# A change to a kernel

A Trainium2 kernel in Tile for eight cores. Each change is traced through the code before it is run; then its result is given, and at the end why.

## The inputs

From the reference program:

~~~python
kernel_name = 'mk_conv_preact_d2_conv_nchw128_r2_985831'
~~~

The reference program's inputs, by name, type and shape, before any split over the cores:

~~~text
x: bfloat16 [16, 64, 64, 64]
L0_conv_w_in: bfloat16 [128, 64]
L0_conv_b_in: bfloat16 [128]
L0_conv_kg_w1: bfloat16 [128, 128]
L0_conv_kg_b1: bfloat16 [128]
L0_conv_kg_w2: bfloat16 [1152, 128]
L0_conv_kg_b2: bfloat16 [1152]
L0_conv_w_out: bfloat16 [64, 128]
L0_conv_b_out: bfloat16 [64]
L1_conv_w_off: bfloat16 [18, 64, 3, 3]
L1_conv_b_off: bfloat16 [18]
L1_conv_w_mask: bfloat16 [9, 64, 3, 3]
L1_conv_b_mask: bfloat16 [9]
L1_conv_w_def: bfloat16 [64, 64, 3, 3]
L1_conv_w_1x1: bfloat16 [64, 91, 1, 1]
L1_conv_b_1x1: bfloat16 [64]
L1_conv_bn_gamma: bfloat16 [64]
L1_conv_bn_beta: bfloat16 [64]
L1_conv_bn_mean: bfloat16 [64]
L1_conv_bn_var: bfloat16 [64]
~~~

## The kernel

This version passes the check below.

~~~python
import contextlib
import numpy as np
import ml_dtypes
import concourse.bass as bass
import concourse.tile as tile
from concourse import mybir
BF = mybir.dt.bfloat16
F32 = mybir.dt.float32
U16 = mybir.dt.uint16
ACT = mybir.ActivationFunctionType
OP = mybir.AluOpType
RNG = 5
MAGIC = 12582912.0
PX = 4096
RING = 6
def input_shard_spec():
    return {"x": (("core_a", "core_b", "hbm"), None, None, None)}
def _first_group(a, ti):
    return (2 * a + ti - 1 - RNG) // 6
def _groups(a, ti):
    lo, hi = 2 * a + ti - 1 - RNG, 2 * a + ti + RNG
    g0 = _first_group(a, ti)
    return [(n, g0 + n) for n in range(3) if 0 <= g0 + n <= 10 and 6 * (g0 + n) <= hi and 6 * (g0 + n) + 5 >= lo]
def _last_group(qd):
    qd = min(qd, 7)
    return max(g for i in range(4) for ti in range(3) for _, g in _groups(4 * qd + i, ti))
def _consts():
    p = np.arange(128)
    bf = ml_dtypes.bfloat16
    ident = np.eye(128)
    sa = np.zeros((32, 128))
    sb = np.zeros((32, 128))
    for lane in range(128):
        b, r, q = lane // 64, lane // 32 % 2, lane % 32
        base = 12 * b + 6 * r
        for hl in range(2):
            sa[base + hl, lane] = 2.0 * (1 + q)
            sb[base + hl, lane] = 2.0 * (1 - q)
            w = 2 if q else 4
            sa[base + w + hl, lane] = -2.0
            sb[base + w + hl, lane] = 2.0
    sa = np.tile(sa, (4, 1))
    sb = np.tile(sb, (4, 1))
    wpk = np.zeros((128, 32))
    for i in range(128):
        wpk[i, (127 - i) // 4] = 16.0 ** ((127 - i) % 4)
    perm = np.zeros((128, 27))
    for t in range(9):
        perm[2 * t, t] = 0.5
        perm[2 * t + 1, 9 + t] = 1.0
        perm[18 + t, 18 + t] = 1.0
    cor = np.zeros((128, 256))
    for t in range(9):
        oob = np.zeros((64, 64))
        for y in range(64):
            for x in range(64):
                oob[y, x] = not (0 <= y + t // 3 - 1 < 64 and 0 <= x + t % 3 - 1 < 64)
        c = np.zeros(256)
        cc = oob[:, [0, 63]].copy()
        cc[0] = 0
        cc[63] = 0
        c[0:128] = -cc.reshape(-1)
        c[128:192] = -oob[0]
        c[192:256] = -oob[63]
        cor[t] = cor[64 + t] = c
    cb = np.concatenate([ident, sa, sb, wpk, perm, cor], axis=1).astype(bf)
    pair = np.where((p[:, None] // 2) == (p[None, :] // 2), 0.5, 0.0)
    a = np.arange(32)
    k = np.arange(9)
    yb = (2 * a[None, :, None] + (p[:, None, None] >= 64) + (k // 3)[None, None, :] - 1) * 0.5 - 0.5
    xb = (p[:, None] % 64) + (k % 3)[None, :] - 1.0
    pg = np.zeros((128, 1))
    for c in range(108):
        pg[c] = 8 * 4369.0 * (c // 6 % 2)
    cf = np.concatenate([pair, yb.reshape(128, -1), xb, pg], axis=1).astype(np.float32)
    cn = np.zeros((3, 32, 9))
    for n in range(3):
        for aa in range(32):
            for kk in range(9):
                cn[n, aa, kk] = 3 * (_first_group(aa, kk // 3) + n) - 1
    cn = np.broadcast_to(cn.reshape(1, -1), (128, 864)).astype(bf)
    return cb, cf, np.ascontiguousarray(cn)
def kernel(tc, ins, outs):
    _body(tc, ins, outs, False)
def _body(tc, ins, outs, solo):
    nc = tc.nc
    pe, dve, act, pool, sp = nc.tensor, nc.vector, nc.scalar, nc.gpsimd, nc.sync
    cb_np, cf_np, cn_np = _consts()
    cb_d = nc.inline_tensor(cb_np, name="c_bf")
    cf_d = nc.inline_tensor(cf_np, name="c_f32")
    cn_d = nc.inline_tensor(cn_np, name="c_cn")
    far_d = nc.dram_tensor("far_tags_scratch", [8, 2, 108, 128], U16)
    tags_d = nc.dram_tensor("tags_scratch", [8, 2, 108, 128], U16)
    pid = None if solo else {e.engine: e.partition_id() for e in (pool, sp)}
    of = outs[0][:, :, :, :].rearrange("b c h w -> (b c) (h w)")
    gat = None if solo else [nc.dram_tensor(f"gathered{q}", [128, 8, 512], BF) for q in range(8)]
    es = contextlib.ExitStack()
    with tc.manual_schedule(engines={mybir.EngineType.PE, mybir.EngineType.Activation, mybir.EngineType.DVE}), es:
        cst = es.enter_context(tc.sbuf_pool(name="cst", bufs=1))
        X1 = cst.tile([128, PX], F32, name="X1")
        G1S = cst.tile([128, 66, 64], BF, name="G1S")
        CB = cst.tile([128, cb_np.shape[1]], BF, name="CB")
        CF = cst.tile([128, cf_np.shape[1]], F32, name="CF")
        CN = cst.tile([128, 3, 288], BF, name="CN")
        ident = CB[:, 0:128]
        SA = CB[:, 128:256]
        SB = CB[:, 256:384]
        WPK = CB[:, 384:416]
        PERM = CB[0:27, 416:443]
        COR = CB[:, 443:699]
        PAIR = CF[:, 0:128]
        YB = CF[:, 128:416].rearrange("p (a k) -> p a k", a=32)
        XB = CF[:, 416:425]
        PG = CF[0:108, 425:426]
        ONE = cst.tile([128, 1], F32, name="ONE")
        NRNG = cst.tile([128, 1], F32, name="NRNG")
        warm_act = cst.tile([128, 1], F32, name="warm_act")
        WD = cst.tile([128, 2, 576], BF, name="WD")
        WOM = cst.tile([128, 64], BF, name="WOM")
        B54 = cst.tile([128, 54], F32, name="B54")
        EB = cst.tile([128, 32, 2, 64], BF, name="EB")
        OFF = cst.tile([128, 32, 2, 27], F32, name="OFF")
        M = cst.tile([128, 32, 9, 2], F32, name="M")
        TG = [[cst.tile([128, 27, 4, 32], U16, name=f"TG{b}_{s}") for s in range(2)] for b in range(2)]
        RTs = [cst.tile([128, 8, 3, 128], BF, name=f"RT{s}") for s in range(2)]
        ZB = [cst.tile([128, 2, 4, 576], BF, name=f"Z{s}") for s in range(RING)]
        G02 = [ZB[RING - 2 + e][:].rearrange("p b s f -> p (b s f)")[:, 0:4224].rearrange("p (h w) -> p h w", w=64) for e in range(2)]
        with tc.sbuf_pool(name="s1", bufs=1) as s1:
            ps1_cm = tc.psum_pool(name="ps1", bufs=2)
            ps1 = ps1_cm.__enter__()
            def stp(shape, dt, nm):
                return ps1.tile(shape, dt, name=nm, tag="setup")
            X = s1.tile([128, PX], BF, name="X")
            xf = ins["x"][:, :, :, :].rearrange("b c h w -> (b c) (h w)")
            for i in range(4):
                (sp if i % 2 == 0 else act).dma_start(out=X[:, i * 1024:(i + 1) * 1024], in_=xf[:, i * 1024:(i + 1) * 1024])
            sp.dma_start(out=CB[:], in_=cb_d[:, :])
            WI = s1.tile([128, 2, 64], BF, name="WI")
            act.dma_start(out=WI[:, 0, :], in_=ins["L0_conv_w_in"][:, :])
            act.dma_start(out=WI[:, 1, :], in_=ins["L0_conv_w_in"][:, :])
            KW1 = s1.tile([128, 128], BF, name="KW1")
            sp.dma_start(out=KW1[:], in_=ins["L0_conv_kg_w1"][:, :])
            KW2 = s1.tile([128, 9, 128], BF, name="KW2")
            act.dma_start(out=KW2[:], in_=ins["L0_conv_kg_w2"][:, :].rearrange("(c t) h -> c t h", t=9))
            sp.dma_start(out=CF[:], in_=cf_d[:, :])
            cols_b = s1.tile([128, 4], BF, name="cols_b")
            cols = s1.tile([128, 4], F32, name="cols")
            sp.dma_start(out=cols_b[:, 0:1], in_=ins["L0_conv_b_in"][:].unsqueeze(1))
            act.dma_start(out=cols_b[:, 1:2], in_=ins["L0_conv_kg_b1"][:].unsqueeze(1))
            for b in range(2):
                pool.dma_start(out=cols_b[64 * b:64 * b + 64, 2:3], in_=ins["L0_conv_b_out"][:].unsqueeze(1))
            B2 = s1.tile([1, 1152], BF, name="B2")
            sp.dma_start(out=B2[:], in_=ins["L0_conv_kg_b2"][:].unsqueeze(0))
            binr = s1.tile([128, 128], BF, name="binr")
            act.dma_start(out=binr[:], in_=ins["L0_conv_b_in"][:].partition_broadcast(128))
            WOT0 = s1.tile([64, 128], BF, name="WOT0")
            pool.dma_start(out=WOT0[:], in_=ins["L0_conv_w_out"][:, :])
            W27r = s1.tile([27, 576], BF, name="W27r")
            pool.dma_start(out=W27r[0:18, :], in_=ins["L1_conv_w_off"][:, :, :, :].rearrange("k c i j -> k (c i j)"))
            pool.dma_start(out=W27r[18:27, :], in_=ins["L1_conv_w_mask"][:, :, :, :].rearrange("k c i j -> k (c i j)"))
            b27c = s1.tile([27, 1], BF, name="b27c")
            pool.dma_start(out=b27c[0:18, :], in_=ins["L1_conv_b_off"][:].unsqueeze(1))
            pool.dma_start(out=b27c[18:27, :], in_=ins["L1_conv_b_mask"][:].unsqueeze(1))
            W1 = s1.tile([64, 91], BF, name="W1")
            pool.dma_start(out=W1[:], in_=ins["L1_conv_w_1x1"][:, :, :, :].rearrange("o i a b -> o (i a b)"))
            WDF = s1.tile([64, 576], BF, name="WDF")
            pool.dma_start(out=WDF[:], in_=ins["L1_conv_w_def"][:, :, :, :].rearrange("o c i j -> o (c i j)"))
            bnb = s1.tile([64, 5], BF, name="bnb")
            for i, nm in enumerate(["gamma", "beta", "mean", "var"]):
                pool.dma_start(out=bnb[:, i:i + 1], in_=ins["L1_conv_bn_" + nm][:].unsqueeze(1))
            pool.dma_start(out=bnb[:, 4:5], in_=ins["L1_conv_b_1x1"][:].unsqueeze(1))
            pool.dma_start(out=CN[:], in_=cn_d[:, :].rearrange("p (n a) -> p n a", n=3))
            ones = s1.tile([1, 128], BF, name="ones")
            ones9 = s1.tile([128, 1], BF, name="ones9")
            nhalf = s1.tile([128, 1], F32, name="nhalf")
            XP = s1.tile([128, 66, 66], BF, name="XP")
            W27 = s1.tile([128, 9, 54], BF, name="W27")
            W1s = s1.tile([64, 192], BF, name="W1s")
            mxn = s1.tile([128, 2], F32, name="mxn")
            dve.memset(nhalf[:], -0.5)
            dve.memset(ONE[:], 1.0)
            dve.memset(NRNG[:], -RNG / 2)
            dve.memset(ones[:], 1.0)
            dve.memset(ones9[:], 1.0)
            dve.memset(mxn[:], 0.0)
            for e in (0, 65):
                dve.memset(XP[:, e, :], 0.0)
                dve.memset(XP[:, :, e:e + 1], 0.0)
                dve.memset(G1S[:, e, :], 0.0)
                for g in G02:
                    dve.memset(g[:, e, :], 0.0)
            dve.memset(G02[0][:, :, 0:1], 0.0)
            dve.memset(G02[1][:, :, 63:64], 0.0)
            pool.memset(W27[:], 0.0)
            pool.memset(W1s[:], 0.0)
            for b in range(2):
                pool.memset(WD[64 * (1 - b):64 * (1 - b) + 64, b, :], 0.0)
            def warm(n):
                wt = ps1.tile([128, 256], F32, name="warm", tag="wo")
                for _ in range(n):
                    pe.matmul(wt[:], lhsT=ident, rhs=CB[:, 0:256], start=True, stop=True)
            def gn_stats(st, nm):
                mv = s1.tile([128, 2], F32, name=nm + "mv")
                dve.bn_aggr(mv[:], st[:].rearrange("p a b -> p (a b)"))
                dve.scalar_tensor_tensor(mv[:, 1:2], mv[:, 0:1], mv[:, 0:1], mv[:, 1:2], op0=OP.mult, op1=OP.add)
                pp = stp([128, 2], F32, nm + "pp")
                pe.matmul(pp[:], lhsT=PAIR, rhs=mv[:], start=True, stop=True)
                warm(25 if nm == "g1" else 20)
                gm = s1.tile([128, 4], F32, name=nm + "gm")
                dve.tensor_copy(gm[:, 0:2], pp[:])
                dve.scalar_tensor_tensor(gm[:, 2:3], gm[:, 0:1], gm[:, 0:1], gm[:, 1:2], op0=OP.mult, op1=OP.subtract)
                dve.tensor_scalar(gm[:, 2:3], gm[:, 2:3], -1.0, 0.0, op0=OP.mult, op1=OP.max)
                dve.tensor_scalar(gm[:, 2:3], gm[:, 2:3], 1e-5, None, op0=OP.add)
                pool.tensor_tensor(gm[:, 2:3], gm[:, 2:3], nhalf[:], op=OP.pow)
                dve.scalar_tensor_tensor(gm[:, 3:4], gm[:, 0:1], -1.0, gm[:, 2:3], op0=OP.mult, op1=OP.mult)
                return mv, gm
            st1 = s1.tile([128, 8, 6], F32, name="st1")
            for i in range(8):
                dve.bn_stats(st1[:, i, :], X[:, 512 * i:512 * i + 512])
            warm(7)
            w_inT = s1.tile([128, 128], F32, name="w_inT")
            t0 = stp([128, 128], BF, "t0")
            pe.transpose(t0[:], WI[:].rearrange("p a b -> p (a b)"), ident)
            act.copy(w_inT[:], t0[:])
            w1T = s1.tile([128, 128], F32, name="w1T")
            t1 = stp([128, 128], BF, "t1")
            pe.transpose(t1[:], KW1[:], ident)
            act.copy(w1T[:], t1[:])
            w2T = s1.tile([128, 9, 128], BF, name="w2T")
            for h in range(2):
                n = 5 - h
                t3 = stp([128, n, 128], BF, "t3")
                for i in range(n):
                    pe.transpose(t3[:, i, :], KW2[:, 5 * h + i, :], ident)
                act.copy(w2T[:, 5 * h:5 * h + n, :], t3[:])
            warm(4)
            w_outT = s1.tile([128, 64], BF, name="w_outT")
            t2 = stp([128, 64], BF, "t2")
            pe.transpose(t2[:], WOT0[:], ident[0:64, 0:64])
            act.copy(w_outT[:], t2[:])
            pool.tensor_copy(cols[:, 0:3], cols_b[:, 0:3])
            bo2 = cols[:, 2:3]
            mv1, gm1 = gn_stats(st1, "g1")
            for b in range(2):
                h = slice(64 * b, 64 * b + 64)
                dve.tensor_scalar(mxn[h, b:b + 1], mv1[h, 0:1], gm1[h, 2:3], gm1[h, 3:4], op0=OP.mult, op1=OP.add)
            for i in range(4):
                dst = XP[:, 1 + 16 * i:17 + 16 * i, 1:65]
                src = X[:, 1024 * i:1024 * i + 1024].rearrange("p (h w) -> p h w", w=64)
                act.activation(dst, src, ACT.Identity, scale=gm1[:, 2:3], bias=gm1[:, 3:4])
            pl = stp([128, 2], F32, "pl")
            pe.matmul(pl[:], lhsT=w_inT[:], rhs=mxn[:], start=True, stop=True)
            pooled = s1.tile([128, 2], F32, name="pooled")
            dve.tensor_scalar(pooled[:], pl[:], cols[:, 0:1], None, op0=OP.add)
            warm(5)
            hp = stp([128, 2], F32, "hp")
            pe.matmul(hp[:], lhsT=w1T[:], rhs=pooled[:], start=True, stop=True)
            hc = s1.tile([128, 2], F32, name="hc")
            dve.tensor_scalar(hc[:], hp[:], cols[:, 1:2], 0.0, op0=OP.add, op1=OP.max)
            warm(6)
            HB = s1.tile([128, 2, 2, 64], BF, name="HB")
            hcb = hc[:].unsqueeze(2).to_broadcast([128, 2, 64])
            dve.tensor_copy(HB[:, 0], hcb)
            dve.tensor_tensor(HB[:, 1], hcb, HB[:, 0], op=OP.subtract)
            Mt = s1.tile([128, 9, 128], BF, name="Mt")
            KBr = s1.tile([128, 9, 128], BF, name="KBr")
            KB = s1.tile([128, 128], BF, name="KB")
            b2v = B2[:].rearrange("p (c t) -> p t c", t=9)
            kps = []
            for i in range(3):
                kp = ps1.tile([128, 3, 128], F32, name="kp", tag=f"y{i % 2}")
                for hl in range(2):
                    pe.matmul(kp[:], lhsT=HB[:, hl].rearrange("p b c -> p (b c)"), rhs=w2T[:, 3 * i:3 * i + 3, :], start=hl == 0, stop=False)
                pe.matmul(kp[:], lhsT=ones[:], rhs=b2v[:, 3 * i:3 * i + 3, :], start=False, stop=True)
                dve.tensor_tensor(Mt[:, 3 * i:3 * i + 3, :], kp[:], w_inT[:].unsqueeze(1).to_broadcast([128, 3, 128]), op=OP.mult)
                kps.append(kp)
            for i in range(3):
                dve.tensor_tensor(KBr[:, 3 * i:3 * i + 3, :], kps[i][:], binr[:].unsqueeze(1).to_broadcast([128, 3, 128]), op=OP.mult)
            for b in range(2):
                sp.dma_start(out=KB[64 * b:64 * b + 9, :], in_=KBr[64 * b:64 * b + 1, :, :])
            mb = s1.tile([128, 2], F32, name="mb")
            st2 = s1.tile([128, 8, 6], F32, name="st2")
            ysl = {}
            def conv(ch):
                ys = [ps1.tile([128, 8, 64], F32, name=f"y{b}", tag=f"y{b}") for b in range(2)]
                for t in range(9):
                    ti, tj = divmod(t, 3)
                    for b in range(2):
                        pe.matmul(ys[b][:], lhsT=Mt[64 * b:64 * b + 64, t, :],
                                  rhs=XP[64 * b:64 * b + 64, 8 * ch + ti:8 * ch + ti + 8, tj:tj + 64], start=t == 0, stop=False)
                if ch == 0:
                    for b in range(2):
                        mp = stp([128, 1], F32, "mp")
                        pe.matmul(mp[:], lhsT=KB[64 * b:64 * b + 9, :], rhs=ones9[64 * b:64 * b + 9, :], start=True, stop=True)
                        dve.tensor_copy(mb[:, b:b + 1], mp[:])
                for b in range(2):
                    kb, rows = KB[64 * b:64 * b + 9, :], slice(64 * b, 64 * b + 9)
                    for e in range(2):
                        if ch == 7 * e:
                            pe.matmul(ys[b][:, 7 * e, :], lhsT=kb, rhs=COR[rows, 128 + 64 * e:192 + 64 * e], start=False, stop=False)
                    pe.matmul(ys[b][:, :, 0:64:63], lhsT=kb, rhs=COR[rows, 16 * ch:16 * ch + 16], start=False, stop=True)
                hms = []
                for b in range(2):
                    hm = s1.tile([128, 512], BF, name="hm", bufs=4)
                    act.activation(hm[:], ys[b][:].rearrange("p a c -> p (a c)"), ACT.Mish, bias=mb[:, b:b + 1])
                    hms.append(hm)
                ysl[ch] = hms
            def proj(ch):
                op_ = ps1.tile([128, 512], F32, name="wo", tag="wo")
                for b in range(2):
                    pe.matmul(op_[64 * b:64 * b + 64, :], lhsT=w_outT[:], rhs=ysl[ch][b][:], start=True, stop=True)
                xs = X1[:, 512 * ch:512 * ch + 512]
                dve.scalar_tensor_tensor(xs, op_[:], bo2, X[:, 512 * ch:512 * ch + 512], op0=OP.add, op1=OP.add)
                dve.bn_stats(st2[:, ch, :], xs)
            bn = s1.tile([64, 8], F32, name="bn")
            W1aT = s1.tile([64, 64], BF, name="W1aT")
            bcol = s1.tile([64, 128], BF, name="bcol")
            ebs = s1.tile([128, 64], BF, name="ebs")
            wdv = WDF[:].rearrange("o (c t) -> o t c", t=9)
            def wprep0():
                pool.tensor_copy(bn[:, 0:5], bnb[:])
                pool.tensor_scalar(bn[:, 5:6], bn[:, 3:4], 1e-5, None, op0=OP.add)
                pool.tensor_tensor(bn[:, 5:6], bn[:, 5:6], nhalf[0:64, :], op=OP.pow)
                pool.tensor_tensor(bn[:, 5:6], bn[:, 5:6], bn[:, 0:1], op=OP.mult)
                pool.tensor_tensor(bn[:, 6:7], bn[:, 4:5], bn[:, 2:3], op=OP.subtract)
                pool.tensor_tensor(bn[:, 6:7], bn[:, 6:7], bn[:, 5:6], op=OP.mult)
                pool.tensor_tensor(bn[:, 6:7], bn[:, 6:7], bn[:, 1:2], op=OP.add)
                pool.tensor_tensor(bn[:, 7:8], bn[:, 5:6], bn[:, 5:6], op=OP.add)
                pool.tensor_copy(bcol[:], bn[:, 6:7].to_broadcast([64, 128]))
                bbc = s1.tile([27, 128], BF, name="bbc")
                pool.tensor_copy(bbc[:], b27c[:].to_broadcast([27, 128]))
                w27p = stp([128, 9, 27], F32, "w27p")
                w27v = W27r[:].rearrange("o (c t) -> o t c", t=9)
                for b in range(2):
                    for t in range(9):
                        pe.matmul(w27p[64 * b:64 * b + 64, t, :], lhsT=w27v[:, t, :], rhs=PERM, start=True, stop=True)
                b54p = stp([128, 27], F32, "b54p")
                pe.matmul(b54p[:], lhsT=bbc[:], rhs=PERM, start=True, stop=True)
                for b in range(2):
                    act.copy(W27[64 * b:64 * b + 64, :, 27 * b:27 * b + 27], w27p[64 * b:64 * b + 64])
                    act.copy(B54[:, 27 * b:27 * b + 27], b54p[:])
                act.activation(W1s[:, 0:64], W1[:, 0:64], ACT.Copy, scale=bn[:, 5:6])
                act.activation(W1s[:, 160:169], W1[:, 64:82:2], ACT.Copy, scale=bn[:, 7:8])
                act.activation(W1s[:, 169:178], W1[:, 65:82:2], ACT.Copy, scale=bn[:, 5:6])
                act.activation(W1s[:, 178:187], W1[:, 82:91], ACT.Copy, scale=bn[:, 5:6])
            def wprep1():
                t5 = stp([128, 2, 64], BF, "t5")
                pe.transpose(t5[0:64, 0, :], W1s[:, 0:64], ident[0:64, 0:64])
                pe.transpose(t5[:, 1, :], W1s[:, 64:192], ident[0:64, 0:64])
                act.copy(W1aT[:], t5[0:64, 0, :])
                act.copy(WOM[:], t5[:, 1, :])
                ebp = stp([128, 64], F32, "ebp")
                pe.matmul(ebp[:], lhsT=bcol[:], rhs=ident[0:64, 0:64], start=True, stop=True)
                act.copy(ebs[:], ebp[:])
                pool.tensor_copy(EB[:].rearrange("p a b o -> p (a b) o"), ebs[:].unsqueeze(1).to_broadcast([128, 64, 64]))
            def wprep2():
                for k0, k1 in ((0, 5), (5, 9)):
                    wp = stp([128, k1 - k0, 64], F32, "wp")
                    for k in range(k0, k1):
                        for b in range(2):
                            pe.matmul(wp[64 * b:64 * b + 64, k - k0, :], lhsT=wdv[:, k, :], rhs=W1aT[:], start=True, stop=True)
                    for b in range(2):
                        h = slice(64 * b, 64 * b + 64)
                        act.copy(WD[h, b, 64 * k0:64 * k1], wp[h].rearrange("p k o -> p (k o)"))
            def zeros():
                for s in range(RING - 2):
                    pool.memset(ZB[s][:, :, 0, :], 0.0)
                for s in range(2):
                    pool.memset(RTs[s][:], 0.0)
                    for b in range(2):
                        pool.memset(TG[b][s][64 * (1 - b):64 * (1 - b) + 64], 0)
            fillers = {1: [zeros], 2: [wprep0], 4: [wprep1], 5: [wprep2]}
            conv(0)
            for ch in range(8):
                if ch < 7:
                    conv(ch + 1)
                for u in fillers.get(ch, []):
                    u()
                proj(ch)
            warm(18)
            _, gm2 = gn_stats(st2, "g2")
            ps1_cm.__exit__(None, None, None)
            ps_o = es.enter_context(tc.psum_pool(name="ps_o", bufs=2, reuse_waits="tile"))
            ps_m = es.enter_context(tc.psum_pool(name="ps_m", bufs=4, reuse_waits="tile"))
            ps_b = es.enter_context(tc.psum_pool(name="ps_b", bufs=2, reuse_waits="tile"))
            cuts = [0, 17, 33, 49, 64]
            sc, bi = gm2[:, 2:3], gm2[:, 3:4]
            x1v = X1[:].rearrange("p (h w) -> p h w", w=64)
            def apply(i):
                src, r = x1v[:, cuts[i]:cuts[i + 1]], slice(1 + cuts[i], 1 + cuts[i + 1])
                act.activation(G1S[:, r, :], src, ACT.Identity, scale=sc, bias=bi)
                dve.tensor_scalar(G02[0][:, r, 1:64], src[:, :, 0:63], sc, bi, op0=OP.mult, op1=OP.add)
                (pool if i >= 1 else dve).tensor_scalar(G02[1][:, r, 0:63], src[:, :, 1:64], sc, bi, op0=OP.mult, op1=OP.add)
            shifted = [G02[0], G1S[:], G02[1]]
            opts = {}
            def off_mm(c):
                opts[c] = opt = (ps_b if c < 2 else ps_o).tile([128, 8, 54], F32, name="opt", tag="pb" if c < 2 else "O")
                for i in range(8):
                    a = 8 * c + i
                    for t in range(9):
                        ti, tj = divmod(t, 3)
                        pe.matmul(opt[:, i, :], lhsT=shifted[tj][:, 2 * a + ti:2 * a + ti + 2, :],
                                  rhs=W27[:, t, :], start=t == 0, stop=t == 8)
            def off_evac(c):
                oc = OFF[:, 8 * c:8 * c + 8]
                dve.tensor_tensor(oc.rearrange("p a b k -> p a (b k)"), opts[c][:], B54[:].unsqueeze(1).to_broadcast([128, 8, 54]), op=OP.add)
            def off_mask(c):
                oc = OFF[:, 8 * c:8 * c + 8]
                act.activation(M[:, 8 * c:8 * c + 8], oc[:, :, :, 18:27].rearrange("p a b k -> p a k b"), ACT.Sigmoid)
            evac_n = [0]
            early = [True]
            def evac(out, in_):
                evac_n[0] += 1
                if not early[0] and evac_n[0] % 3 == 0:
                    dve.tensor_copy(out, in_)
                else:
                    act.copy(out, in_)
            def zgen_units(g, slot=None):
                zb = ZB[g % RING if slot is None else slot]
                def unit(sl, h, b):
                    def run():
                        j = 3 * g + sl
                        zp = ps_m.tile([128, 288], F32, name="zp", tag="m")
                        pe.matmul(zp[:], lhsT=G1S[:, 1 + 2 * j:3 + 2 * j, :],
                                  rhs=WD[:, b, 288 * h:288 * h + 288], start=True, stop=True)
                        evac(zb[:, b][:, 1 + sl, 288 * h:288 * h + 288], zp[:])
                    return run
                def zero(sl):
                    def run():
                        for b in range(2):
                            pool.memset(zb[:, b][:, 1 + sl, :], 0.0)
                    return run
                us = []
                for sl in range(3):
                    if 3 * g + sl >= 32:
                        us.append(zero(sl))
                    else:
                        us += [unit(sl, h, b) for h in range(2) for b in range(2)]
                return us
            zs, later = [], []
            for g in range(_last_group(0) + 1):
                for at, u in enumerate(zgen_units(g)):
                    (zs if at % 4 < 2 else later).append(u)
            def zpop(k):
                for u in zs[:k]:
                    u()
                del zs[:k]
            for c in range(4):
                apply(c)
            for c in range(4):
                off_mm(c)
                zpop((0, 4, 6, 3)[c])
        s2 = es.enter_context(tc.sbuf_pool(name="s2", bufs=1, reuse_waits="tile"))
        off_evac(0)
        chunks = [(0, 1), (1, 1), (2, 2), (4, 2), (6, 2)]
        chunk_of = {q: (i, q - q0) for i, (q0, nq) in enumerate(chunks) for q in range(q0, q0 + nq)}
        def prep_units(c, far=None):
            q0, nq = chunks[c] if far is None else (c, 1)
            a0, na = 4 * q0, 4 * nq
            F = 18 * na
            oc = OFF[:, a0:a0 + na]
            mc = M[:, a0:a0 + na].rearrange("p a k b -> p (a k b)")
            RT = RTs[c % 2 if far is None else 1][:, 0:na]
            first = c < 2 or far is not None
            groups = CN[:, :, 9 * a0:9 * a0 + 9 * na] if far is None else far[:]
            td = tags_d if far is None else far_d
            def t_(name, shape, dt=F32):
                return s2.tile([128] + shape, dt, name=name, tag=f"{name}{nq}" if far is None else f"far_{name}", bufs=2 if first and far is None else 1)
            V = {}
            def akb(t):
                return t.rearrange("p (a k b) -> p a k b", a=na, k=9)
            def u_y():
                z, f = t_("z", [F]), t_("f", [F])
                j = t_("j", [2, F], BF)
                dve.tensor_tensor(akb(z[:]), oc[:, :, :, 0:9].rearrange("p a b k -> p a k b"),
                                  YB[:, a0:a0 + na].unsqueeze(3).to_broadcast([128, na, 9, 2]), op=OP.add)
                dve.tensor_scalar(f[:], z[:], MAGIC, MAGIC, op0=OP.add, op1=OP.subtract)
                dve.tensor_tensor(z[:], z[:], f[:], op=OP.subtract)
                dve.scalar_tensor_tensor(j[:, 0], z[:], 0.0, f[:], op0=OP.is_ge, op1=OP.add)
                dve.tensor_copy(j[:, 1], f[:])
                V.update(z=z, j=j)
            def u_w():
                z, VW = V["z"], t_("VW", [F, 2, 3])
                dve.scalar_tensor_tensor(z[:], z[:], -1.0, z[:], op0=OP.mult, op1=OP.max)
                dve.tensor_tensor(VW[:, :, 0, 0], z[:], mc, op=OP.mult)
                dve.scalar_tensor_tensor(VW[:, :, 1, 0], mc, 0.5, VW[:, :, 0, 0], op0=OP.mult, op1=OP.subtract)
                V.update(VW=VW)
            def u_x():
                xc, H4, fx = t_("xc", [F]), t_("H4", [F, 2], BF), t_("fx", [F, 2])
                dve.tensor_tensor(akb(xc[:]), oc[:, :, :, 9:18].rearrange("p a b k -> p a k b"),
                                  XB.unsqueeze(1).unsqueeze(3).to_broadcast([128, na, 9, 2]), op=OP.add)
                for v in range(2):
                    dve.tensor_scalar(H4[:, :, v], xc[:], 32.0 - v, 4.0, op0=OP.is_ge, op1=OP.mult)
                V.update(fx=fx, H4=H4, xc=xc)
            def u_vw():
                VW, fx = V["VW"], V["fx"]
                dve.scalar_tensor_tensor(fx[:], V["H4"][:], -8.0, V["xc"][:].unsqueeze(2).to_broadcast([128, F, 2]), op0=OP.mult, op1=OP.add)
                dve.tensor_tensor(VW[:, :, :, 1:3], VW[:, :, :, 0:1].to_broadcast([128, F, 2, 2]),
                                  fx[:].unsqueeze(2).to_broadcast([128, F, 2, 2]), op=OP.mult)
            def rt(hl):
                return RT.rearrange("p a j (g q) -> p (a j) g q", g=4)[:, :, 0:3, hl:24:2]
            def vwv():
                return V["VW"][:].rearrange("p (a j g b) r i -> p (a j) g (b r i)", a=na, j=3, g=3, b=2)
            def u_hi():
                act.copy(rt(0), vwv())
            def u_om():
                act.copy(RT[:, :, 0:2, 96:114], oc[:, :, :, 0:18])
                act.copy(RT[:, :, 0:2, 114:123], M[:, a0:a0 + na].rearrange("p a k b -> p a b k"))
            def u_lo():
                (dve if first else pool).tensor_tensor(rt(1), vwv(), rt(0), op=OP.subtract)
            def u_t1():
                t1 = t_("t1", [2, 3, 9 * na, 2], BF)
                for r in range(2):
                    (dve if first else pool).tensor_tensor(
                        t1[:, r], V["j"][:, r].rearrange("p (ak b) -> p ak b", b=2).unsqueeze(1).to_broadcast([128, 3, 9 * na, 2]),
                        groups.unsqueeze(3).to_broadcast([128, 3, 9 * na, 2]), op=OP.subtract)
                V.update(t1=t1)
            def u_t2():
                t1, t2 = V["t1"], t_("t2", [2, 3, 9 * na, 2], BF)
                f1 = t1[:].rearrange("p r n c b -> p (r n c b)")
                dve.tensor_scalar(f1, f1, 0.0, None, op0=OP.max)
                dve.scalar_tensor_tensor(t2[:].rearrange("p r n c b -> p (r n c b)"), f1, 3.0, f1, op0=OP.is_le, op1=OP.mult)
                V.update(t2=t2, T=t_("T", [2, 9 * na, 2, 2, 3], BF))
            def u_T(r, v):
                def run():
                    eng = pool if (r, v) in (((0, 0),) if first else ((0, 0), (0, 1), (1, 0))) else dve
                    eng.tensor_tensor(V["T"][:, :, :, r, v, :].rearrange("p b c n -> p c b n"),
                                      V["t2"][:, r].rearrange("p n c b -> p c b n"),
                                      V["H4"][:, :, v].rearrange("p (c b) -> p c b", b=2).unsqueeze(3).to_broadcast([128, 9 * na, 2, 3]), op=OP.add)
                return run
            def u_tag():
                tp = ps_m.tile([108, 2, na, 32], F32, name="tp", tag="m")
                T = V["T"][:].rearrange("p b (a k) r v n -> p b a (k r v n)", k=9)
                for b in range(2):
                    for i in range(na):
                        pe.matmul(tp[:, b, i, :], lhsT=T[:, b, i], rhs=WPK, start=True, stop=True)
                tgs = s2.tile([108, 2, nq, 128], U16, name="tgs", tag=f"tgs{nq}" if far is None else "far_tgs", bufs=2 if far is None else 1)
                act.activation(tgs[:].rearrange("p b q e -> p (b q e)"), tp[:].rearrange("p b a e -> p (b a e)"), ACT.Identity, bias=PG)
                for b in range(2):
                    sp.dma_start(out=td[q0:q0 + nq, b].rearrange("q p e -> p q e"), in_=tgs[:, b])
            Ts = [u_T(r, v) for r in range(2) for v in range(2)]
            return [u_y, u_x, u_t1, u_t2] + Ts + [u_w, u_vw, u_hi, u_om, u_lo, u_tag]
        Rt = {}
        def tag_loads(qd, far=False):
            slot, td = (1, far_d) if far else (qd % 2, tags_d)
            for x0, x1, v in ((1, 32, 0), (0, 1, 1)):
                for b in range(2):
                    tg = TG[b][slot]
                    for r in range(2):
                        src = td[qd, b].rearrange("(k r v n) e -> r v k (n e)", k=9, r=2, v=2)
                        lo = 64 * b + 32 * r
                        sp.dma_start(out=tg[lo + x0:lo + x1].rearrange("p (k n) t e -> p k (n t e)", k=9),
                                     in_=src[r, v].partition_broadcast(x1 - x0))
        def r_units(qd, far=False):
            rt_, at = (RTs[1], 0) if far else (RTs[chunk_of[qd][0] % 2], 4 * chunk_of[qd][1])
            def unit(j):
                def run():
                    if j == 0:
                        Rt[qd] = s2.tile([128, 3, 512], BF, name="R", tag="far_R" if far else "R", bufs=1 if far else 2)
                    rp = ps_m.tile([128, 4, 128], BF, name="rp", tag="m")
                    for i in range(4):
                        pe.transpose(rp[:, i, :], rt_[:, at + i, j, :], ident)
                    evac(Rt[qd][:, j, :], rp[:].rearrange("p a b -> p (a b)"))
                return run
            return [unit(j) for j in range(3)]
        Ot, Ss, pas, pbs = {}, {}, {}, {}
        def init_o(qd):
            Ot[qd] = O = ps_o.tile([128, 4, 2, 64], F32, name="O", tag="O")
            pe.matmul(O[:], lhsT=ident, rhs=EB[:, 4 * qd:4 * qd + 4], start=True, stop=False)
            for b in range(2):
                for i in range(4):
                    pe.matmul(O[:, i, b, :], lhsT=Rt[qd][96:128, b, 128 * i:128 * i + 128], rhs=WOM[96:128, :], start=False, stop=False)
        steps = [(qd, k) for qd in range(8) for k in range(9)]
        def do_pa(s):
            qd, k = steps[s]
            j, g = divmod(k, 3)
            pas[s] = ps_m.tile([128, 512], F32, name="pa", tag="m")
            pe.matmul(pas[s][:], lhsT=SA[32 * g:32 * g + 32, :], rhs=Rt[qd][32 * g:32 * g + 32, j, :], start=True, stop=True)
        def do_pb(s):
            qd, k = steps[s]
            j, g = divmod(k, 3)
            pbs[s] = ps_b.tile([128, 512], F32, name="pb", tag="pb")
            pe.matmul(pbs[s][:], lhsT=SB[32 * g:32 * g + 32, :], rhs=Rt[qd][32 * g:32 * g + 32, j, :], start=True, stop=True)
        def pair_ab(s):
            for i in range(s, s + 2):
                do_pa(i)
            for i in range(s, s + 2):
                do_pb(i)
            for i in range(s, s + 2):
                do_s(i)
        def do_s(s):
            sa_ = s2.tile([128, 512], BF, name="sa_", tag="sa_", bufs=3)
            S = s2.tile([128, 512], BF, name="S", tag="S", bufs=6)
            act.activation(sa_[:], pas.pop(s)[:], ACT.Relu)
            dve.scalar_tensor_tensor(S[:], pbs.pop(s)[:], 0.0, sa_[:], op0=OP.max, op1=OP.min)
            Ss[s] = S
        def sparse(s, i0, i1):
            qd, k = steps[s]
            S, O = Ss[s], Ot[qd]
            for i in range(i0, i1):
                gl = _groups(4 * qd + i, k // 3)
                for b in range(2):
                    for gi, (n, gg) in enumerate(gl):
                        last = k == 8 and i == 3 and b == 1 and gi == len(gl) - 1
                        pe.matmul_sparse(O[:, i, b, :], lhsT=S[:, 128 * i:128 * i + 128], tags=TG[b][qd % 2][:, 3 * k + n, i, :],
                                         rhs=ZB[gg % RING][:, b][:, :, 64 * k:64 * k + 64], start=False, stop=last)
        def far_flag():
            big = s2.tile([128, 32, 2, 9], BF, name="big")
            hit = s2.tile([128, 2], F32, name="hit")
            dy = OFF[:, :, :, 0:9]
            for e, sign in enumerate((1.0, -1.0)):
                act.activation(big[:], dy, ACT.Relu, scale=sign, bias=NRNG[:], accum_out=hit[:, e:e + 1])
            cnt = ps_m.tile([1, 1], F32, name="cnt", tag="m")
            for e in range(2):
                pe.matmul(cnt[:], lhsT=hit[:, e:e + 1], rhs=ONE[:], start=e == 0, stop=e == 1)
            flag = s2.tile([1, 1], F32, name="flag")
            act.copy(flag[:], cnt[:])
            return flag[:].bitcast(mybir.dt.int32)
        def far_pass(kept):
            far = s2.tile([128, 3, 36], BF, name="far")
            for sl in range(3):
                pool.memset(ZB[3 + sl][:, :, 0, :], 0.0)
            for m in range(4):
                for n in range(3):
                    dve.memset(far[:, n, :], float(3 * (3 * m + n) - 1))
                    if 3 * m + n <= 10:
                        for u in zgen_units(3 * m + n, 3 + n):
                            u()
                for qd in range(8):
                    us = prep_units(qd, far)
                    for u in us:
                        u()
                    tag_loads(qd, True)
                    for u in r_units(qd, True):
                        u()
                    O = ps_o.tile([128, 4, 2, 64], F32, name="O", tag="O")
                    eb = EB[:, 4 * qd:4 * qd + 4]
                    todo = [(k, i, b, n) for k in range(9) for i in range(4) for b in range(2) for n in range(3)
                            if 3 * m + n <= 10 and 3 * m + n not in [g for _, g in _groups(4 * qd + i, k // 3)]]
                    pe.matmul(O[:], lhsT=ident, rhs=eb, start=True, stop=not todo)
                    for k in range(9):
                        if any(t[0] == k for t in todo):
                            do_pa(9 * qd + k)
                            do_pb(9 * qd + k)
                            do_s(9 * qd + k)
                        for t in todo:
                            if t[0] == k:
                                _, i, b, n = t
                                pe.matmul_sparse(O[:, i, b, :], lhsT=Ss[9 * qd + k][:, 128 * i:128 * i + 128], tags=TG[b][1][:, 3 * k + n, i, :],
                                                 rhs=ZB[3 + n][:, b][:, :, 64 * k:64 * k + 64], start=False, stop=t == todo[-1])
                    act.copy(eb, O[:])
            Rt.clear()
            Rt.update(kept)
        SOt = {}
        def send(cc, qd, oq):
            if solo:
                sp.dma_start(out=of[0:128, 512 * qd:512 * qd + 512], in_=oq[:])
            else:
                cc.remote_dma_broadcast_einops(gat[qd][:, :, :], oq[:], remote_sem=cc.sems[qd], repeat="R p f -> S p R f")
        def fetch(cc, qds, eng):
            if not solo:
                for q in qds:
                    cc.wait_inc(cc.sems[q], 16, acquire=[gat[q][:, :, :]])
                for arm in tc.Switch({eng.engine: pid[eng.engine]}, 8):
                    if arm == 0:
                        for q in qds:
                            eng.dma_start(out=of[:, 512 * q:512 * q + 512].rearrange("(r p) f -> p r f", p=128), in_=gat[q][:, :, :])
        def finish_units(cc, qd):
            def u1():
                SO = s2.tile([128, 4, 128], BF, name="SO", tag="SO", bufs=2)
                act.activation(SO[:].rearrange("p a b -> p (a b)"), Ot.pop(qd)[:].rearrange("p a b o -> p (a b o)"), ACT.Silu)
                SOt[qd] = SO
            def u2():
                fp = ps_m.tile([128, 4, 128], BF, name="fp", tag="m")
                for i in range(4):
                    pe.transpose(fp[:, i, :], SOt[qd][:, i, :], ident)
                sl = slice(512 * qd, 512 * qd + 512)
                oq = s2.tile([128, 512], BF, name="oq", tag="oq", bufs=4)
                dve.tensor_tensor(oq[:], fp[:].rearrange("p a b -> p (a b)"), X1[:, sl], op=OP.add)
                send(cc, qd, oq)
            return [u1, u2]
        def main(cc):
            main_(cc)
        def main_(cc):
            zdone = _last_group(0) + 1
            p0, p1 = prep_units(0), prep_units(1)
            def run(us):
                for u in us:
                    u()
            run(p0[:8])
            off_mask(0)
            off_evac(1)
            off_mask(1)
            p0[-1]()
            tag_loads(0)
            run(p0[8:10])
            off_evac(2)
            off_evac(3)
            run(p0[10:12])
            flag = far_flag()
            run(p0[12:-1])
            zpop(3)
            run(r_units(0))
            off_mask(2)
            off_mask(3)
            act.activation(warm_act[:], ONE[:], ACT.Silu)
            run(p1[:8])
            with tc.If(nc.values_load(flag) == 0, preferred_fallthrough_block=False) as near:
                pass
            with near.Else():
                far_pass(dict(Rt))
            early[0] = False
            init_o(0)
            pair_ab(0)
            zpop(6)
            pair_ab(2)
            zpop(100)
            n = len(steps)
            zq = later
            pend = {s: [] for s in range(n + 1)}
            side = {s: [] for s in range(n + 1)}
            def sp_put(table, qd, slots, units):
                for at, u in zip(slots, units):
                    table[9 * qd + at].append(u)
            sp_put(side, 0, (0, 0, 0, 1, 1), p1[8:-1])
            sp_put(pend, 0, (0,), p1[-1:])
            for c, q, slots in ((2, 0, (3, 4, 5, 6, 7, 7, 7, 7, 7, 8, 8, 9, 9, 10)),
                                (3, 1, (2, 3, 4, 5, 6, 6, 6, 6, 10, 11, 12, 13, 14, 10)),
                                (4, 3, (2, 3, 4, 5, 6, 6, 6, 6, 10, 11, 12, 13, 14, 10))):
                us = prep_units(c)
                sp_put(side, q, slots[:-1], us[:-1])
                sp_put(pend, q, slots[-1:], us[-1:])
            for qd in range(8):
                if qd < 7:
                    sp_put(pend, qd, (2, 3, 4), r_units(qd + 1))
                    sp_put(side, qd, (2,), [lambda q=qd + 1: tag_loads(q)])
                if qd > 0:
                    f1, f2 = finish_units(cc, qd - 1)
                    sp_put(side, qd, (0,), [f1])
                    sp_put(pend, qd, (int(qd < 7),), [f2])
                if qd == 4:
                    sp_put(side, qd, (6,), [lambda: fetch(cc, (0, 1, 2), pool)])
            zlast = 10
            for s in range(n):
                qd, k = steps[s]
                if k == 0:
                    while zdone <= zlast and zdone - RING < (8 * qd - 6) // 6 and zdone <= _last_group(qd + 1 + min(qd, 1)):
                        zq += zgen_units(zdone)
                        zdone += 1
                if s == 1:
                    for r in range(RING - 2, RING):
                        pool.memset(ZB[r][:, :, 0, :], 0.0)
                for _ in range(1 + (qd == 0)):
                    if zq:
                        zq.pop(0)()
                if s % 2 == 0 and s + 2 < n:
                    for i in range(s + 2, s + 4):
                        if steps[i][1] == 0:
                            init_o(steps[i][0])
                    if s + 4 < n:
                        pair_ab(s + 4)
                for u in side[s]:
                    u()
                sparse(s, 0, 2)
                for _ in range(1 + (qd == 0)):
                    if zq:
                        zq.pop(0)()
                for u in pend[s]:
                    u()
                sparse(s, 2, 4)
            for u in finish_units(cc, 7):
                u()
            fetch(cc, (3, 4, 5, 6, 7), sp)
        if solo:
            main(None)
        else:
            with tc.collective(replica_groups=[list(range(8))], shared_outs=[g[:, :, :] for g in gat], sems=8) as cc:
                main(cc)
~~~

## The check

Each version is built for the chip and then run in the instruction-level simulator with its race detector on. The run must end, and the outputs must be finite and agree with the reference within bounds. A version can fail by a data race, a semaphore race, a deadlock, NaN or inf, wrong values, a read of memory that it has not written, or a refusal by the build. The simulator fills memory that was never written with NaN and refuses most reads of bytes that still belong to an earlier tile. Tile gives a tile its slot at its first write; tiles of one tag take their slots in the order in which the code first writes them, while other ready work may be reordered; a deadlock over slots is found when the kernel is built.

## Change 1, to the kernel above

~~~diff
--- before.py
+++ after.py
@@ -411,7 +411,7 @@
             early = [True]
             def evac(out, in_):
                 evac_n[0] += 1
-                if not early[0] and evac_n[0] % 3 == 0:
+                if not early[0] and evac_n[0] % (3 if evac_n[0] > 80 else 6) == 0:
                     dve.tensor_copy(out, in_)
                 else:
                     act.copy(out, in_)
@@ -724,7 +724,7 @@
                     table[9 * qd + at].append(u)
             sp_put(side, 0, (0, 0, 0, 1, 1), p1[8:-1])
             sp_put(pend, 0, (0,), p1[-1:])
-            for c, q, slots in ((2, 0, (3, 4, 5, 6, 7, 7, 7, 7, 7, 8, 8, 9, 9, 10)),
+            for c, q, slots in ((2, 0, (2, 3, 8, 11, 13, 13, 13, 13, 4, 5, 6, 7, 7, 16)),
                                 (3, 1, (2, 3, 4, 5, 6, 6, 6, 6, 10, 11, 12, 13, 14, 10)),
                                 (4, 3, (2, 3, 4, 5, 6, 6, 6, 6, 10, 11, 12, 13, 14, 10))):
                 us = prep_units(c)
@@ -733,7 +733,7 @@
             for qd in range(8):
                 if qd < 7:
                     sp_put(pend, qd, (2, 3, 4), r_units(qd + 1))
-                    sp_put(side, qd, (2,), [lambda q=qd + 1: tag_loads(q)])
+                    sp_put(side, qd, (8 if qd == 1 else 2,), [lambda q=qd + 1: tag_loads(q)])
                 if qd > 0:
                     f1, f2 = finish_units(cc, qd - 1)
                     sp_put(side, qd, (0,), [f1])
~~~

### Trace

1. The diff, hunk by hunk.
 - `evac`: the modulus becomes 6 up to call 80 and 3 after. It only chooses between `dve.tensor_copy` and `act.copy` for PSUM evacuations into ZB and R.
 - Chunk 2 slots: fourteen units, counted from step 0, move. The pool tags are the `s2` tags with suffix 2 (z2, f2, j2, xc2, H42, fx2, VW2, t12, t22, T2, tgs2), plus RTs[0], `tp` in `ps_m` tag "m", and `tags_d[2:4]`.
 - `tag_loads(2)` moves from side step 11 to side step 17. It touches TG[0][0] and TG[1][0].

2. `evac`. Both engines may read PSUM and write bf16 to SBUF, and both already serve this function. The counter also counts early calls, which matters only for the split. No operand changes, so this closes as a change of load.

3. Unit positions for chunk 2. `return [u_y, u_x, u_t1, u_t2] + Ts + [u_w, u_vw, u_hi, u_om, u_lo, u_tag]` zipped with the new slots gives: u_y 2, u_x 3, u_w 4, u_vw 5, u_hi 6, u_om 7, u_lo 7, u_t1 8, u_t2 11, four T units 13, u_tag in pend 16.

4. Does the new order break a value inside chunk 2? u_w overwrites z with its absolute value at step 4, before u_t1. But u_t1 reads only `V["j"]`, which u_y filled. u_vw at 5 reads xc and H4 from step 3 and VW from step 4. The dictionary keys all exist when read. This closes on `V.update(z=z, j=j)` and `V.update(fx=fx, H4=H4, xc=xc)`.

5. Are R and tags ready for quad 2? r_units(2) run in pend 11, 12, 13, after u_hi, u_om and u_lo (6, 7, 7). u_tag stores `tags_d[2:4]` in pend 16, and `tag_loads(2)` reads it in side 17, later in code order. The sparse matmuls of quad 2 begin at step 18; those of quad 0, the earlier users of TG slot 0, end at step 8. The order closes; only slack shrinks.

6. Who shares the `s2` tiles? `tag=f"{name}{nq}"` and `bufs=2 if first and far is None else 1`. Chunks 2 and 3 are (2, 2) and (4, 2): nq is 2 for both, `first` is false, so each `t_` tag has one slot shared by both. Chunk 3 keeps base 9: u_y 11, u_x 12, u_t1 13, u_t2 14, T units 15, u_tag pend 19, u_w 19, u_vw 20. The lifetimes must be compared.
 - z2: last chunk 2 read at 4, chunk 3 write at 11. j2: last read at 8, write at 11. Both close.
 - xc2: last read at 5, write at 12. Closes.
 - t12: last read in u_t2 at 11, write at 13. t22: last read at 13, write at 14. Both close.
 - H42: chunk 2's T units read `V["H4"][:, :, v]` at 13. Chunk 3's u_x writes a new H4 by `dve.tensor_scalar(H4[:, :, v], ...)` at 12. This does not close.
 - T2: chunk 3's T units write at 15, while chunk 2's u_tag reads T through `pe.matmul(tp[:, b, i, :], lhsT=T[:, b, i], ...)` in pend 16. This is inverted as well.

7. Follow H42. The chunk 3 H4 tile needs its slot at its first write, on DVE at step 12. The only slot belongs to chunk 2's H4 until all its accessors are done. For non-first chunks, `eng = pool if (r, v) in ... ((0, 0), (0, 1), (1, 0)) else dve`, so T(1,1) is a DVE reader, coded at step 13. `tc.manual_schedule(engines={... DVE})` names DVE, so its stream keeps code order, and the Trainium skill states the DVE queue is strict FIFO. The step 12 write waits for T(1,1), and T(1,1) sits behind that write. That is a cycle on one engine.

8. Could that escape? Before the diff the T units sat at side 7, well before 12, so the shared slot was free. Neither u_x nor T is conditional, and a second slot is excluded by `bufs ... else 1`. `reuse_waits="tile"` is not defined in the printed lines, but no wait on that tile can be met before its own last reader. The stale data alternative would require the slot to be handed over early, which allocation by release does not do.

9. Weighing: hunks 1 and 3 are harmless. Hunk 2 makes chunk 3's H4 claim the sole slot one step before chunk 2's last DVE reader of it; the T2 inversion is a second hazard behind it. The H4 cycle holds on every schedule, so the forecast is a slot deadlock that the build finds.

Verdict before the run: it deadlocks (chance of passing: 3 in 100).

### Result

The version deadlocked.

~~~text
concourse.bass_interp.DeadlockException: Deadlock detected!
Tile H4_11789 (needed by I-11792, InstTensorScalarPtr from kernel.py::493) is waiting for a slot of tag 'H42' of pool 's2' (bufs=1); all of that tag's slots are held by H4_11396.
If the tiles on a line above must be live at the same time, raise bufs= for their tag or give some of them another tag.
Core 0, ins I-11793, InstTensorScalarPtr from kernel.py::493 deadlocked waiting for instruction I-11792, InstTensorScalarPtr from kernel.py::493 to start in instruction I-11793
Core 0, ins I-11814, InstTensorCopy from kernel.py::415 deadlocked waiting for instruction I-11793, InstTensorScalarPtr from kernel.py::493 to start in instruction I-11814
Core 0, ins I-11833, InstTensorTensor from kernel.py::527 deadlocked waiting for instruction I-11814, InstTensorCopy from kernel.py::415 to start in instruction I-11833
Core 0, ins I-11857, InstTensorCopy from kernel.py::415 deadlocked waiting for instruction I-11833, InstTensorTensor from kernel.py::527 to start in instruction I-11857
Core 0, ins I-11884, InstTensorScalarPtr from kernel.py::595 deadlocked waiting for instruction I-11857, InstTensorCopy from kernel.py::415 to start in instruction I-11884
Core 0, ins I-11888, InstTensorScalarPtr from kernel.py::595 deadlocked waiting for instruction I-11884, InstTensorScalarPtr from kernel.py::595 to start in instruction I-11888
Core 0, ins I-11890, InstTensorScalarPtr from kernel.py::521 deadlocked waiting for instruction I-11888, InstTensorScalarPtr from kernel.py::595 to start in instruction I-11890
Core 0, ins I-11891, InstTensorScalarPtr from kernel.py::522 deadlocked waiting for instruction I-11890, InstTensorScalarPtr from kernel.py::521 to complete in instruction I-11891
Core 0, ins I-11922, InstTensorCopy from kernel.py::415 deadlocked waiting for instruction I-11891, InstTensorScalarPtr from kernel.py::522 to start in instruction I-11922
Core 0, ins I-11923, InstTensorTens
~~~

## Trying a fix

Step 7 found it: I-11792, chunk 3's `H4_11789` write at step 12, needs the `H42` slot held by chunk 2's `H4_11396`, whose DVE reader comes at 13. Step 6's T2 inversion, 15 against 16, is cured too. The printed message is cut at I-11923.

~~~diff
--- before.py
+++ after.py
@@ -725,5 +725,5 @@
             sp_put(side, 0, (0, 0, 0, 1, 1), p1[8:-1])
             sp_put(pend, 0, (0,), p1[-1:])
-            for c, q, slots in ((2, 0, (2, 3, 8, 11, 13, 13, 13, 13, 4, 5, 6, 7, 7, 16)),
+            for c, q, slots in ((2, 0, (2, 3, 8, 11, 11, 11, 11, 11, 4, 5, 6, 7, 7, 14)),
                                 (3, 1, (2, 3, 4, 5, 6, 6, 6, 6, 10, 11, 12, 13, 14, 10)),
                                 (4, 3, (2, 3, 4, 5, 6, 6, 6, 6, 10, 11, 12, 13, 14, 10))):
~~~

Chunk 2's T units now follow `u_t2` inside side 11, before chunk 3 claims H42 at 12. Its `u_tag` in pend 14 reads T2 before chunk 3 writes it at 15, and stores the tags before `tag_loads(2)` at 17. The other shared tags already close. No tile or byte is added. The remaining risk is a wait across engines around the three Pool T units, but their inputs are all coded by step 11. Chance of passing: 93 in 100.

The patched version passed the check.

The run confirms that this order of chunk 2's units builds and agrees with the reference; the patched version was not run on a chip. The patch cures the fault and adds no buffer. It gives up two steps of the delay of the T units and of `u_tag`; the other moved units, `evac` and `tag_loads(2)` keep the change, and no run tested any of them alone. Chunk 4 starts at 29, after chunk 3's last unit at 23, so nothing there needs mending.

## Why change 1 failed

A tag with one slot gives it to the next tile at that tile's first write, and only after the last use of the tile that holds it. Where `manual_schedule` keeps an engine in code order, that engine's last read must therefore be coded before its write to the next tile. Before the change the T units stood at step 7 and `u_tag` at 10, ahead of chunk 3's writes at 12 and 15.

On a chip. The build stops while the instructions are being ordered, so no program exists and nothing reaches a chip.

The trace in hindsight. Steps 6 and 7 decided it: one slot shared by two chunks, and a DVE write coded before the DVE read that frees it.

Step 4 is false in "`u_t1` reads only `V["j"]`": it also reads `groups`, the CN slice. Of the V entries j is the one it reads, so the conclusion holds.

The result settles the doubt in step 8 about `reuse_waits="tile"`, which the printed lines do not define: the slot was not handed over early.

Whether the T2 inversion of step 6 alone would deadlock was not run. The patched version lacks it: `u_tag` reads in pend 14, and chunk 3 writes at 15.

To carry over. When units of one chunk are delayed in an interleaved schedule, list for each single-slot tag the last read of the old chunk and the first write of the next chunk sharing it; where one engine kept in code order does both, the read must be coded first.
